# A change to a kernel

A Trainium2 kernel in Tile for eight cores. Each change is traced through the code before it is run; then its result is given, and at the end why.

## The inputs

From the reference program:

~~~python
kernel_name = 'mk_sandwich_d1_jaxref_r4_6669b2'
~~~

The reference program's inputs, by name, type and shape, before any split over the cores:

~~~text
L0_attn_x: bfloat16 [8, 512, 256]
L0_attn_w_q: bfloat16 [256, 1024]
L0_attn_w_kv: bfloat16 [256, 2048]
L0_attn_w_out: bfloat16 [1024, 256]
L0_attn_b_out: bfloat16 [256]
L0_attn_scale: bfloat16 [1, 16, 1, 1]
L0_ffn_w1_w: bfloat16 [1024, 256]
L0_ffn_w1_s: bfloat16 [1024]
L0_ffn_w2_w: bfloat16 [1024, 256]
L0_ffn_w2_s: bfloat16 [1024]
L0_ffn_h1_w: bfloat16 [1024, 1024]
L0_ffn_h1_s: bfloat16 [1024]
L0_ffn_h2_w: bfloat16 [1024, 1024]
L0_ffn_h2_s: bfloat16 [1024]
L0_ffn_w3_w: bfloat16 [256, 1024]
L0_ffn_w3_s: bfloat16 [256]
~~~

## The kernel

This version passes the check below.

~~~python
import concourse.bass as bass
from concourse import mybir
from concourse.masks import make_identity
AF = mybir.ActivationFunctionType
ALU = mybir.AluOpType
BF = mybir.dt.bfloat16
F32 = mybir.dt.float32
SHARD = ("core_a", "core_b", "hbm")
ALL = [list(range(8))]
PSUM = bass.MemoryType.PSUM
ENG = mybir.EngineType
def input_shard_spec():
    return {
        "L0_attn_x": (SHARD, None, None),
        "L0_ffn_w1_w": (SHARD, None),
        "L0_ffn_w2_w": (SHARD, None),
        "L0_ffn_h1_w": (SHARD, None),
        "L0_ffn_h2_w": (SHARD, None),
        "L0_ffn_w3_w": (None, SHARD),
    }
def kernel(tc, ins, outs):
    nc = tc.nc
    I = {k.replace("L0_", ""): v[tuple(slice(None) for _ in v.shape)] for k, v in ins.items()}
    out = outs[0]
    from contextlib import ExitStack
    with ExitStack() as ctx:
        cst = ctx.enter_context(tc.tile_pool(name="cst", bufs=1))
        x_sb = cst.tile([128, 4, 256], BF, name="x_sb")
        x_d = I["attn_x"][0].rearrange("(t p) d -> p t d", p=128)
        nc.sync.dma_start(out=x_sb[:, 0:2, :], in_=x_d[:, 0:2, :])
        nc.scalar.dma_start(out=x_sb[:, 2:4, :], in_=x_d[:, 2:4, :])
        wq = cst.tile([128, 2, 1024], BF, name="wq")
        wk = cst.tile([128, 2, 1024], BF, name="wk")
        wv = cst.tile([128, 2, 1024], BF, name="wv")
        wq_d = I["attn_w_q"].rearrange("(k p) n -> p k n", p=128)
        wkv_d = I["attn_w_kv"].rearrange("(k p) n -> p k n", p=128)
        nc.sync.dma_start(out=wq[:, :, 0:512], in_=wq_d[:, :, 0:512])
        nc.scalar.dma_start(out=wk[:, :, 0:512], in_=wkv_d[:, :, 0:512])
        nc.sync.dma_start(out=wv[:, :, 0:512], in_=wkv_d[:, :, 1024:1536])
        nc.sync.dma_start(out=wq[:, :, 512:1024], in_=wq_d[:, :, 512:1024])
        nc.sync.dma_start(out=wk[:, :, 512:1024], in_=wkv_d[:, :, 512:1024])
        nc.sync.dma_start(out=wv[:, :, 512:1024], in_=wkv_d[:, :, 1536:2048])
        raw12 = cst.tile([128, 512], BF, name="raw12")
        rawh1 = cst.tile([128, 1024], BF, name="rawh1")
        rawh2 = cst.tile([128, 1024], BF, name="rawh2")
        raw3 = cst.tile([128, 2, 128], BF, name="raw3")
        nc.sync.dma_start(out=raw12[:, 0:256], in_=I["ffn_w1_w"])
        nc.sync.dma_start(out=raw12[:, 256:512], in_=I["ffn_w2_w"])
        nc.sync.dma_start(out=rawh1[:], in_=I["ffn_h1_w"])
        nc.sync.dma_start(out=rawh2[:], in_=I["ffn_h2_w"])
        nc.sync.dma_start(out=raw3[:], in_=I["ffn_w3_w"].rearrange("(a p) i -> p a i", p=128))
        wo = cst.tile([128, 8, 256], BF, name="wo")
        nc.sync.dma_start(out=wo[:], in_=I["attn_w_out"].rearrange("(k p) n -> p k n", p=128))
        ident = cst.tile([128, 128], BF, name="ident")
        make_identity(nc, ident[:])
        scl = cst.tile([128, 16], BF, name="scl")
        nc.gpsimd.dma_start(out=scl[:], in_=I["attn_scale"].rearrange("a h b c -> (a b c) h").to_broadcast([128, 16]))
        srow = cst.tile([34, 128], BF, name="srow")
        for n, nm in enumerate(("w1_s", "w2_s", "h1_s", "h2_s")):
            nc.sync.dma_start(out=srow[n * 8:n * 8 + 8, :], in_=I["ffn_" + nm].rearrange("(a p) -> a p", p=128))
        nc.sync.dma_start(out=srow[32:34, :], in_=I["ffn_w3_s"].rearrange("(a p) -> a p", p=128))
        bo = cst.tile([128, 256], BF, name="bo")
        nc.gpsimd.memset(bo[:], 0.0)
        nc.sync.dma_start(out=bo[0:1, :], in_=I["attn_b_out"].rearrange("(a n) -> a n", a=1))
        warm = cst.tile([128, 512], BF, name="warm")
        nc.vector.memset(warm[:], 0.0)
        ones1 = cst.tile([128, 128], BF, name="ones1")
        nc.vector.memset(ones1[:], 1.0)
        sel2 = cst.tile([128, 2], BF, name="sel2")
        nc.vector.memset(sel2[:], 0.0)
        nc.vector.memset(sel2[0:64, 0:1], 1.0)
        nc.vector.memset(sel2[64:128, 1:2], 1.0)
        nhalf = cst.tile([128, 4], F32, name="nhalf")
        nc.vector.memset(nhalf[:], -0.5)
        rbs = [cst.tile([128, 4, 128], BF, name=f"rb{i}") for i in range(2)]
        for t in rbs:
            nc.gpsimd.memset(t[:], 0.0)
        V = cst.tile([128, 4, 16, 65], BF, name="V")
        nc.gpsimd.memset(V[:, :, :, 64:65], 1.0)
        selT = cst.tile([128, 4, 128], BF, name="selT")
        G1 = cst.tile([128, 8, 512], BF, name="G1")
        G2 = cst.tile([128, 8, 1024], BF, name="G2")
        G3 = cst.tile([128, 8, 1280], BF, name="G3")
        loc1 = cst.tile([128, 512], BF, name="loc1")
        loc2 = cst.tile([128, 1024], BF, name="loc2")
        loc3 = cst.tile([128, 1280], BF, name="loc3")
        ev = [cst.tile([128, 8, 256], BF, name=f"ev{t}") for t in range(4)]
        ev.append(cst.tile([64, 8, 256], BF, name="ev4"))
        scol = cst.tile([128, 34], F32, name="scol")
        hs1 = cst.tile([128, 8], F32, name="hs1")
        s12 = cst.tile([128, 8], F32, name="s12")
        qk = ctx.enter_context(tc.tile_pool(name="qk", bufs=1))
        wrk = ctx.enter_context(tc.tile_pool(name="wrk", bufs=2))
        sml = ctx.enter_context(tc.tile_pool(name="sml", bufs=4))
        ps = ctx.enter_context(tc.tile_pool(name="ps", bufs=2, space=PSUM))
        evd = nc.dram_tensor("evd", [128, 8, 1024], BF)
        cc = ctx.enter_context(tc.collective(replica_groups=ALL, shared_outs=[G1[:], G2[:], G3[:]] + [e[:] for e in ev] + [evd[:]], sems=9))
        ctx.enter_context(tc.manual_schedule(engines={ENG.PE, ENG.Activation, ENG.DVE, ENG.Pool}))
        nc.scalar.preload_act_table_set("natural_log_exp_and_others")
        def pj(shape, dt, name):
            return ps.tile(shape, dt, name=name, tag="pj", bufs=3)
        def allgather(i, dst, src):
            cc.remote_dma_broadcast_einops(dst[:], src, remote_sem=cc.sems[i], repeat="R p f -> S p R f")
            cc.wait_inc(cc.sems[i], 16, acquire=[dst[:]])
        OT = qk.tile([128, 8, 512], BF, name="OT")
        qh = qk.tile([128, 8, 512], BF, name="qh")
        kh = qk.tile([128, 8, 512], BF, name="kh")
        wps = ps.tile([128, 512], F32, name="wps", tag="O", bufs=1)
        def warmup(n):
            for _ in range(n):
                nc.tensor.matmul(wps[:], lhsT=ones1[:], rhs=warm[:], start=True, stop=True)
        warmup(7)
        xnT = cst.tile([128, 2, 512], BF, name="xnT")
        raws, sqs, rTs, pts = {}, {}, {}, {}
        def Amm(g, i, tag="pj", lo=0, n=512):
            pp, a = i // 2, i % 2
            w = wk if a else wq
            p = 2 * g + pp
            if (a, p) not in pts:
                pts[a, p] = ps.tile([128, 512], F32, name="pt", tag=tag, bufs=3 if tag == "pj" else 2)
            pt = pts[a, p]
            for k in range(2):
                nc.tensor.matmul(pt[:, lo:lo + n], lhsT=w[:, k, p * 128:(p + 1) * 128], rhs=xnT[:, k, lo:lo + n], start=(k == 0), stop=(k == 1))
        def Aev(g, i):
            pp, a = i // 2, i % 2
            p = 2 * g + pp
            pt = pts.pop((a, p))
            raw = wrk.tile([128, 512], BF, name="raw", bufs=8)
            if g >= 1 and i == 3:
                nc.vector.tensor_copy(out=raw[:], in_=pt[:])
            else:
                nc.scalar.copy(raw[:], pt[:])
            raws[a, p] = raw
            sq = wrk.tile([128, 512], BF, name="sq", bufs=5)
            eng = nc.gpsimd if g >= 1 and i in (0, 1) else nc.vector
            eng.tensor_tensor(out=sq[:], in0=raw[:], in1=raw[:], op=ALU.mult)
            sqs[a, p] = sq
        def A(g, i, tag="pj"):
            Amm(g, i, tag)
            Aev(g, i)
        mv = cst.tile([128, 4, 2], F32, name="mv")
        xn = cst.tile([128, 4, 256], BF, name="xn")
        for c in range(2):
            sts = [sml.tile([128, 6], F32, name="st") for _ in range(2)]
            for t in range(2):
                nc.vector.bn_stats(out=sts[t][:], in_=x_sb[:, 2 * c + t, :])
            for t in range(2):
                nc.vector.bn_aggr(out=mv[:, 2 * c + t, :], in_=sts[t][:])
            for t in (2 * c, 2 * c + 1):
                nc.vector.tensor_scalar(out=xn[:, t, :], in0=x_sb[:, t, :], scalar1=mv[:, t, 0:1], scalar2=None, op0=ALU.subtract)
            tp = pj([128, 2, 256], BF, "tpx")
            for t in range(2):
                for k in range(2):
                    nc.tensor.transpose(tp[:, k, t * 128:(t + 1) * 128], xn[:, 2 * c + t, k * 128:(k + 1) * 128], ident[:])
            nc.scalar.copy(xnT[:, :, c * 256:(c + 1) * 256], tp[:])
            if c == 0:
                Amm(0, 0, "S", 0, 256)
                Amm(0, 1, "S", 0, 256)
        var = cst.tile([128, 4, 1], F32, name="var")
        nc.vector.tensor_scalar(out=var[:], in0=mv[:, :, 1:2], scalar1=1e-5, scalar2=None, op0=ALU.add)
        irs2 = cst.tile([128, 4, 1], F32, name="irs2")
        nc.vector.reciprocal(out=irs2[:], in_=var[:])
        rs = cst.tile([128, 4, 1], F32, name="rs")
        nc.scalar.activation(rs[:], var[:], AF.Ln)
        nc.scalar.activation(rs[:], rs[:], AF.Exp, scale=-0.5)
        rsk = cst.tile([128, 4, 1], F32, name="rsk")
        nc.vector.tensor_scalar(out=rsk[:], in0=rs[:], scalar1=1024.0, scalar2=None, op0=ALU.mult)
        for b in range(4):
            nc.vector.tensor_copy(out=selT[:, b, :].rearrange("p (h d) -> p h d", d=64), in_=ident[:, 2 * b:2 * b + 2].unsqueeze(2).to_broadcast([128, 2, 64]))
        esc = cst.tile([128, 16], F32, name="esc")
        rse = cst.tile([128, 4, 16], F32, name="rse")
        def Bss(g):
            ss = pj([128, 4, 8], F32, "ss")
            for pp in range(2):
                for a in range(2):
                    c = a * 4 + pp * 2
                    for t in range(4):
                        nc.tensor.matmul(ss[:, t, c:c + 2], lhsT=sqs[a, 2 * g + pp][:, t * 128:(t + 1) * 128], rhs=sel2[:], start=True, stop=True)
            sm = sml.tile([128, 4, 8], F32, name="sm")
            nc.vector.tensor_tensor(out=sm[:], in0=ss[:], in1=irs2[:].to_broadcast([128, 4, 8]), op=ALU.mult)
            nc.vector.tensor_scalar(out=sm[:], in0=sm[:], scalar1=1e-24, scalar2=None, op0=ALU.max)
            sms[g] = sm
        sms = {}
        def Brs(g):
            sm = sms.pop(g)
            nc.scalar.activation(sm[:], sm[:], AF.Ln, scale=float(2 ** 20))
            r = sml.tile([128, 4, 8], F32, name="r")
            nc.scalar.activation(r[:], sm[:], AF.Exp, scale=-0.5)
            rb = rbs[g % 2]
            nc.vector.tensor_tensor(out=rb[:, :, 0:4], in0=r[:, :, 0:4], in1=rse[:, :, g * 4:(g + 1) * 4], op=ALU.mult)
            nc.vector.tensor_tensor(out=rb[:, :, 4:8], in0=r[:, :, 4:8], in1=rsk[:].to_broadcast([128, 4, 4]), op=ALU.mult)
        def Btr(g):
            rb = rbs[g % 2]
            tr = pj([128, 512], BF, "tr")
            for t in range(4):
                nc.tensor.transpose(tr[:, t * 128:(t + 1) * 128], rb[:, t, :], ident[:])
            rT = wrk.tile([128, 512], BF, name="rT", bufs=2)
            nc.vector.tensor_copy(out=rT[:], in_=tr[:])
            rTs[g] = rT
        def C(g, pp):
            for a, dst in ((0, qh), (1, kh)):
                p = 2 * g + pp
                bc = pj([128, 512], F32, "bc")
                nc.tensor.matmul(bc[:], lhsT=selT[:, a * 2 + pp, :], rhs=rTs[g][:], start=True, stop=True)
                nc.vector.tensor_tensor(out=dst[:, p, :], in0=bc[:], in1=raws[a, p][:], op=ALU.mult)
        vts = {}
        def vmm(hh, t, tag="pj"):
            pt = ps.tile([128, 512], F32, name="pt", tag=tag, bufs=3 if tag == "pj" else 2)
            for k in range(2):
                nc.tensor.matmul(pt[:], lhsT=xnT[:, k, t * 128:(t + 1) * 128], rhs=wv[:, k, hh * 512:(hh + 1) * 512], start=(k == 0), stop=(k == 1))
            vts[hh, t] = pt
        def vev(hh, t):
            dst = V[:, t, hh * 8:(hh + 1) * 8, 0:64]
            src = vts.pop((hh, t))[:].rearrange("p (h d) -> p h d", d=64)
            if hh == 1 or t == 2:
                nc.vector.tensor_scalar(out=dst, in0=src, scalar1=rs[:, t, :], scalar2=None, op0=ALU.mult)
            else:
                nc.scalar.mul(dst, src, rs[:, t, :])
        def vproj(hh, t):
            vmm(hh, t)
            vev(hh, t)
        UN = [(0, 0), (0, 1), (1, 0), (0, 2), (0, 3), (1, 1), (0, 4), (0, 5), (1, 2), (0, 6), (0, 7), (1, 3), (1, 4), (1, 5), (1, 6), (1, 7)]
        PTs, osbs = {}, {}
        def S(n, jj):
            c, p = UN[n]
            if jj == 0:
                PTs[n] = wrk.tile([128, 2, 2, 2, 256], BF, name="PT", bufs=3)
            s = ps.tile([128, 2, 2, 256], F32, name="S", tag="S", bufs=2)
            for j in range(2):
                for hh in range(2):
                    sl = slice(hh * 64, hh * 64 + 64)
                    jt = jj * 2 + j
                    nc.tensor.matmul(s[:, hh, j, :], lhsT=kh[sl, p, jt * 128:(jt + 1) * 128], rhs=qh[sl, p, c * 256:(c + 1) * 256], start=True, stop=True)
            nc.scalar.activation(PTs[n][:, jj], s[:], AF.Exp)
        def AV(n, tag="O"):
            c, p = UN[n]
            PT = PTs.pop(n)
            osb = wrk.tile([128, 2, 128], BF, name="osb")
            O = ps.tile([128, 2, 2, 65], F32, name="O", tag=tag, bufs=1 if tag == "O" else 3)
            for hh in range(2):
                for t in range(2):
                    for j in range(4):
                        nc.tensor.matmul(O[:, hh, t, :], lhsT=PT[:, j // 2, hh, j % 2, t * 128:(t + 1) * 128], rhs=V[:, j, 2 * p + hh, :], start=(j == 0), stop=(j == 3))
            ri = sml.tile([128, 2, 2, 1], F32, name="ri")
            nc.vector.reciprocal(out=ri[:], in_=O[:, :, :, 64:65])
            nc.vector.tensor_tensor(out=osb[:].rearrange("p t (h d) -> p h t d", d=64), in0=O[:, :, :, 0:64], in1=ri[:].to_broadcast([128, 2, 2, 64]), op=ALU.mult)
            osbs[n] = osb
        def TO(n):
            c, p = UN[n]
            osb = osbs.pop(n)
            tp = pj([128, 256], BF, "tpo")
            for t in range(2):
                nc.tensor.transpose(tp[:, t * 128:(t + 1) * 128], osb[:, t, :], ident[:])
            nc.vector.tensor_copy(out=OT[:, p, c * 256:(c + 1) * 256], in_=tp[:])
        def tblocks(dst, blocks):
            tw = pj([128, 1024], BF, "tw")
            n = len(blocks)
            for b, src in enumerate(blocks):
                nc.tensor.transpose(tw[:, b * 128:(b + 1) * 128], src, ident[:])
            nc.vector.tensor_copy(out=dst, in_=tw[:, 0:n * 128])
        def scales():
            ts = pj([128, 34], BF, "ts")
            nc.tensor.transpose(ts[:], srow[:], ident[0:34, 0:34])
            nc.vector.tensor_copy(out=scol[:], in_=ts[:])
            nc.vector.tensor_scalar(out=hs1[:], in0=scol[:, 0:8], scalar1=0.5, scalar2=None, op0=ALU.mult)
            nc.vector.tensor_tensor(out=s12[:], in0=hs1[:], in1=scol[:, 8:16], op=ALU.mult)
            for a in range(2):
                nc.vector.tensor_scalar(out=raw3[:, a, :], in0=raw3[:, a, :], scalar1=scol[:, 32 + a:33 + a], scalar2=None, op0=ALU.mult)
        def W(i):
            if i == 0:
                tblocks(loc1[:], [raw12[:, b * 128:(b + 1) * 128] for b in range(4)])
                allgather(0, G1, loc1[:])
            elif i == 1 or i == 2:
                o = (i - 1) * 512
                tblocks(loc2[:, o:o + 512], [rawh1[:, o + b * 128:o + (b + 1) * 128] for b in range(4)])
                if i == 2:
                    allgather(1, G2, loc2[:])
            elif i == 3:
                tblocks(loc3[:, 0:512], [rawh2[:, b * 128:(b + 1) * 128] for b in range(4)])
            elif i == 4:
                tblocks(loc3[:, 512:1024], [rawh2[:, b * 128:(b + 1) * 128] for b in range(4, 8)])
                tblocks(loc3[:, 1024:1280], [raw3[:, a, :] for a in range(2)])
                allgather(2, G3, loc3[:])
        x2 = cst.tile([128, 4, 256], F32, name="x2")
        xb = cst.tile([128, 4, 256], F32, name="xb")
        xn2T = cst.tile([128, 2, 512], BF, name="xn2T")
        def stats2(srcs, n=2):
            m = sml.tile([128, n, 2], F32, name=f"m{n}")
            sts = [sml.tile([128, 6], F32, name="st") for _ in range(n)]
            for i in range(n):
                nc.vector.bn_stats(out=sts[i][:], in_=srcs[i])
            for i in range(n):
                nc.vector.bn_aggr(out=m[:, i, :], in_=sts[i][:])
            r = sml.tile([128, n, 1], F32, name=f"rst{n}")
            nc.vector.tensor_scalar(out=r[:], in0=m[:, :, 1:2], scalar1=1e-5, scalar2=None, op0=ALU.add)
            nc.gpsimd.tensor_tensor(out=r[:], in0=r[:], in1=nhalf[:, 0:n].unsqueeze(2), op=ALU.pow)
            return m, r
        ys, L = {}, {}
        def OP(c, t):
            if t == 0:
                ys[c] = pj([128, 2, 256], F32, "y")
            y = ys[c]
            for p in range(8):
                nc.tensor.matmul(y[:, t, :], lhsT=OT[:, p, c * 256 + t * 128:c * 256 + (t + 1) * 128], rhs=wo[:, p, :], start=(p == 0), stop=False)
            nc.tensor.matmul(y[:, t, :], lhsT=ones1[:], rhs=bo[:], start=False, stop=True)
        def LN(c, step):
            y = ys[c]
            T = 2 * c
            if step == 0:
                L[c] = stats2([y[:, 0, :], y[:, 1, :]])
            elif step == 1:
                m, r = L[c]
                for t in range(2):
                    nc.vector.scalar_tensor_tensor(out=x2[:, T + t, :], in0=y[:, t, :], scalar=r[:, t, :], in1=x_sb[:, T + t, :], op0=ALU.mult, op1=ALU.add)
                mr = sml.tile([128, 2, 1], F32, name="mr")
                nc.vector.tensor_tensor(out=mr[:], in0=m[:, :, 0:1], in1=r[:], op=ALU.mult)
                m2, r2 = stats2([x2[:, T, :], x2[:, T + 1, :]])
                L[c] = (mr, m2, r2)
            elif step == 2:
                mr, m2, r2 = L[c]
                nb = sml.tile([128, 2, 1], F32, name="nb")
                nc.vector.scalar_tensor_tensor(out=nb[:], in0=m2[:, :, 0:1], scalar=-1.0, in1=r2[:], op0=ALU.mult, op1=ALU.mult)
                xn2 = wrk.tile([128, 2, 256], BF, name="xn2")
                if c == 1:
                    nc.scalar.activation(xn2[:, 0, :], x2[:, T, :], AF.Identity, scale=r2[:, 0, :], bias=nb[:, 0, :])
                for t in range(c, 2):
                    nc.vector.tensor_scalar(out=xn2[:, t, :], in0=x2[:, T + t, :], scalar1=r2[:, t, :], scalar2=nb[:, t, :], op0=ALU.mult, op1=ALU.add)
                for t in range(2):
                    nc.gpsimd.tensor_tensor(out=xb[:, T + t, :], in0=x2[:, T + t, :], in1=mr[:, t, :].to_broadcast([128, 256]), op=ALU.subtract)
                L[c] = xn2
            else:
                xn2 = L[c]
                tp = pj([128, 2, 256], BF, "tp2")
                for t in range(2):
                    for k in range(2):
                        nc.tensor.transpose(tp[:, k, t * 128:(t + 1) * 128], xn2[:, t, k * 128:(k + 1) * 128], ident[:])
                nc.scalar.copy(xn2T[:, :, c * 256:(c + 1) * 256], tp[:])
        h = [[[cst.tile([128, 256], BF, name=f"h{l}_{c}_{m}") for m in range(8)] for c in range(2)] for l in range(2)]
        h.append(h[0])
        def w12(c, m):
            cs = slice(c * 256, (c + 1) * 256)
            if m % 2 == 0:
                z = ps.tile([128, 2, 256], F32, name="zz", tag="S", bufs=2)
            else:
                z = pj([128, 2, 256], F32, "zz")
            z1, z2 = z[:, 0, :], z[:, 1, :]
            for k in range(2):
                nc.tensor.matmul(z1, lhsT=G1[:, m, k * 128:(k + 1) * 128], rhs=xn2T[:, k, cs], start=(k == 0), stop=(k == 1))
            for k in range(2):
                nc.tensor.matmul(z2, lhsT=G1[:, m, 256 + k * 128:256 + (k + 1) * 128], rhs=xn2T[:, k, cs], start=(k == 0), stop=(k == 1))
            th = wrk.tile([128, 256], F32, name="th", bufs=3)
            nc.scalar.activation(th[:], z1, AF.Tanh, scale=hs1[:, m:m + 1])
            if m % 2 == 0:
                u = wrk.tile([128, 256], F32, name="u", bufs=3)
                nc.vector.scalar_tensor_tensor(out=u[:], in0=th[:], scalar=1.0, in1=z1, op0=ALU.add, op1=ALU.mult)
                nc.vector.scalar_tensor_tensor(out=h[0][c][m][:], in0=z2, scalar=s12[:, m:m + 1], in1=u[:], op0=ALU.mult, op1=ALU.mult)
            else:
                z2s = wrk.tile([128, 256], BF, name="z2s", bufs=2)
                nc.scalar.mul(z2s[:], z2, s12[:, m:m + 1])
                ub = wrk.tile([128, 256], BF, name="ub", bufs=2)
                nc.vector.scalar_tensor_tensor(out=ub[:], in0=th[:], scalar=1.0, in1=z1, op0=ALU.add, op1=ALU.mult)
                nc.vector.tensor_tensor(out=h[0][c][m][:], in0=z2s[:], in1=ub[:], op=ALU.mult)
        def hid(l, c, ms, lo=0, n=256):
            G = G2 if l == 1 else G3
            ms = list(ms)
            zs = {}
            def mm(m, ks):
                if m not in zs:
                    zs[m] = pj([128, n], F32, "z")
                for k in ks:
                    nc.tensor.matmul(zs[m][:], lhsT=G[:, m, k * 128:(k + 1) * 128], rhs=h[l - 1][c][k][:, lo:lo + n], start=(k == 0), stop=(k == 7))
            for m in ms:
                if m == 0 and len(ms) > 1:
                    mm(0, range(7))
                    mm(1, range(7))
                    mm(0, [7])
                elif m == 1 and 0 in ms:
                    mm(1, [7])
                else:
                    mm(m, range(8))
                col = 8 + l * 8 + m
                nc.scalar.activation(h[l][c][m][:, lo:lo + n], zs[m][:], AF.Gelu, scale=scol[:, col:col + 1])
        fin = cst.tile([128, 4, 256], BF, name="fin")
        yy = {}
        TILES = [(0, 128), (128, 128), (256, 128), (384, 64), (448, 64)]
        def w3(i):
            lo, n = TILES[i]
            t, o = lo // 128, lo % 128
            yy[i] = ps.tile([128, 256], F32, name="y3", tag="S", bufs=2)
            for k in range(8):
                nc.tensor.matmul(yy[i][o:o + n, :], lhsT=h[2][t // 2][k][:, lo % 256:lo % 256 + n], rhs=G3[:, k, 1024:1280], start=(k == 0), stop=(k == 7))
        def fin_ln(i):
            lo, n = TILES[i]
            t, o = lo // 128, lo % 128
            P = slice(o, o + n)
            y = yy[i][P, :]
            st = sml.tile([128, 6], F32, name="st")
            nc.vector.bn_stats(out=st[P], in_=y)
            m = sml.tile([128, 2], F32, name="m1")
            nc.vector.bn_aggr(out=m[P], in_=st[P])
            r = sml.tile([128, 1], F32, name="rst1")
            nc.vector.tensor_scalar(out=r[P], in0=m[P, 1:2], scalar1=1e-5, scalar2=None, op0=ALU.add)
            nc.gpsimd.tensor_tensor(out=r[P], in0=r[P], in1=nhalf[P, 0:1], op=ALU.pow)
            tmp = wrk.tile([128, 256], F32, name="tmp")
            nc.vector.tensor_scalar(out=tmp[P], in0=y, scalar1=m[P, 0:1], scalar2=None, op0=ALU.subtract)
            nc.vector.scalar_tensor_tensor(out=fin[P, t, :], in0=tmp[P], scalar=r[P], in1=xb[P, t, :], op0=ALU.mult, op1=ALU.add)
        def send(i):
            lo, n = TILES[i]
            t, o = lo // 128, lo % 128
            P = slice(o, o + n)
            e = ev[i][0:n]
            cc.remote_dma_broadcast_einops(e, fin[P, t, :], remote_sem=cc.sems[3 + i], repeat="R p f -> S p R f")
            cc.wait_inc(cc.sems[3 + i], 16, acquire=[e])
            nc.sync.dma_start(out=out[:, lo:lo + n, :].rearrange("r p d -> p r d"), in_=e)
        flag = cst.tile([1, 1], mybir.dt.int32, name="flag")
        regs = {}
        def unsafe_flag():
            mx = sml.tile([1, 1], F32, name="mx")
            nc.vector.tensor_reduce(out=mx[:], in_=scl[0:1, :], axis=mybir.AxisListType.X, op=ALU.max)
            nc.vector.tensor_scalar(out=flag[:], in0=mx[:], scalar1=4.0, scalar2=None, op0=ALU.is_gt)
        def load_flag():
            regs["unsafe"] = nc.values_load(flag[0:1, 0:1], min_val=0, max_val=1)
        def max_attention():
            with tc.For_i(0, 8, 1) as i:
                p = bass.ds(i, 1)
                osf = wrk.tile([128, 4, 128], BF, name="osf", tag="raw", bufs=8)
                qc = wrk.tile([128, 512], BF, name="qc", tag="raw", bufs=8)
                nc.vector.tensor_copy(out=qc[:], in_=qh[:, p, :].rearrange("d o i -> d (o i)"))
                kc = wrk.tile([128, 512], BF, name="kc", tag="raw", bufs=8)
                nc.vector.tensor_copy(out=kc[:], in_=kh[:, p, :].rearrange("d o i -> d (o i)"))
                vc = wrk.tile([128, 4, 2, 65], BF, name="vc", bufs=1)
                nc.vector.tensor_copy(out=vc[:], in_=V[:, :, bass.ds(2 * i, 2), :])
                for hh in range(2):
                    sl = slice(hh * 64, hh * 64 + 64)
                    for it in range(4):
                        isl = slice(it * 128, (it + 1) * 128)
                        s = ps.tile([128, 512], F32, name="Sf", tag="S", bufs=2)
                        nc.tensor.matmul(s[:], lhsT=qc[sl, isl], rhs=kc[sl, :], start=True, stop=True)
                        nm = sml.tile([128, 1], F32, name="nm")
                        nc.vector.tensor_reduce(out=nm[:], in_=s[:], axis=mybir.AxisListType.X, op=ALU.max, negate=True)
                        P = wrk.tile([128, 512], BF, name="Pf", tag="raw", bufs=8)
                        nc.scalar.activation(P[:], s[:], AF.Exp, bias=nm[:])
                        tp = pj([128, 512], BF, "tpf")
                        for j in range(4):
                            nc.tensor.transpose(tp[:, j * 128:(j + 1) * 128], P[:, j * 128:(j + 1) * 128], ident[:])
                        PT = wrk.tile([128, 4, 128], BF, name="PTf", tag="sq", bufs=5)
                        nc.vector.tensor_copy(out=PT[:].rearrange("p a b -> p (a b)"), in_=tp[:])
                        O = ps.tile([128, 65], F32, name="Of", tag="O", bufs=1)
                        for j in range(4):
                            nc.tensor.matmul(O[:], lhsT=PT[:, j, :], rhs=vc[:, j, hh, :], start=(j == 0), stop=(j == 3))
                        ri = sml.tile([128, 1], F32, name="rif")
                        nc.vector.reciprocal(out=ri[:], in_=O[:, 64:65])
                        nc.vector.tensor_scalar(out=osf[:, it, sl], in0=O[:, 0:64], scalar1=ri[:], scalar2=None, op0=ALU.mult)
                tp = pj([128, 512], BF, "tpf")
                for it in range(4):
                    nc.tensor.transpose(tp[:, it * 128:(it + 1) * 128], osf[:, it, :], ident[:])
                nc.vector.tensor_copy(out=OT[:, p, :].rearrange("d o i -> d (o i)"), in_=tp[:])
        Amm(0, 0, "S", 256, 256)
        Aev(0, 0)
        Amm(0, 1, "S", 256, 256)
        Aev(0, 1)
        A(0, 2)
        A(0, 3)
        vmm(0, 0, "S")
        vmm(0, 1, "S")
        nc.scalar.activation(esc[:], scl[:], AF.Exp)
        nc.vector.tensor_tensor(out=rse[:], in0=rsk[:].to_broadcast([128, 4, 16]), in1=esc[:].unsqueeze(1).to_broadcast([128, 4, 16]), op=ALU.mult)
        Bss(0)
        Brs(0)
        unsafe_flag()
        vev(0, 0)
        A(1, 0)
        vev(0, 1)
        A(1, 1)
        Btr(0)
        Amm(1, 2)
        C(0, 0)
        Aev(1, 2)
        fill = {
            0: [lambda: C(0, 1), lambda: A(1, 3), lambda: vproj(0, 2)],
            1: [lambda: vproj(0, 3), lambda: Bss(1), lambda: Brs(1)],
            2: [lambda: A(2, 0)],
            3: [lambda: Btr(1), lambda: vproj(1, 0)],
            4: [lambda: C(1, 0), lambda: A(2, 1)],
            5: [lambda: C(1, 1), lambda: A(2, 2)],
            7: [lambda: Bss(2), lambda: Brs(2), lambda: vproj(1, 1)],
            8: [lambda: A(3, 0)],
            9: [lambda: Btr(2), lambda: vproj(1, 2)],
            10: [lambda: C(2, 0), lambda: A(3, 1)],
            11: [lambda: C(2, 1), lambda: A(3, 2)],
            12: [lambda: A(3, 3)],
            13: [lambda: Bss(3), lambda: Brs(3), lambda: vproj(1, 3)],
            6: [lambda: A(2, 3), load_flag],
            14: [lambda: nc.scalar.preload_act_table_set("exp_and_others"), scales],
            15: [lambda: Btr(3)],
            16: [lambda: C(3, 0)],
            17: [lambda: C(3, 1)],
            19: [lambda: W(0)],
            20: [lambda: W(1)],
            21: [lambda: W(2)],
            22: [lambda: W(3)],
            23: [lambda: W(4)],
            24: [lambda: TO(10), lambda: OP(0, 0)],
            25: [lambda: OP(0, 1)],
            26: [lambda: LN(0, 0)],
            28: [lambda: LN(0, 1)],
            30: [lambda: LN(0, 2)],
            31: [lambda: LN(0, 3)],
        }
        for n in range(16):
            S(n, 0)
            if n < 0:
                S(n, 1)
            for f in fill.get(2 * n, ()):
                f()
            if n >= 0:
                S(n, 1)
            if n >= 2 and n != 12:
                TO(n - 2)
            if n >= 1:
                AV(n - 1)
            for f in fill.get(2 * n + 1, ()):
                f()
        AV(15, "pj")
        TO(14)
        w12(0, 0)
        w12(0, 1)
        TO(15)
        w12(0, 2)
        w12(0, 3)
        w12(0, 4)
        nc.scalar.preload_act_table_set("gelu_and_others")
        OP(1, 0)
        w12(0, 5)
        w12(0, 6)
        w12(0, 7)
        OP(1, 1)
        LN(1, 0)
        LN(1, 1)
        hid(1, 0, range(0, 3))
        LN(1, 2)
        hid(1, 0, range(3, 6))
        LN(1, 3)
        hid(1, 0, range(6, 8))
        w12(1, 0)
        for m in range(1, 8):
            w12(1, m)
            hid(2, 0, [m - 1])
        hid(2, 0, [7])
        hid(1, 1, [0, 1], 0, 128)
        w3(0)
        w3(1)
        fin_ln(0)
        send(0)
        fin_ln(1)
        send(1)
        hid(1, 1, range(2, 8), 0, 128)
        hid(2, 1, range(8), 0, 128)
        hid(1, 1, [0, 1], 128, 128)
        w3(2)
        fin_ln(2)
        send(2)
        hid(1, 1, range(2, 8), 128, 128)
        hid(2, 1, range(8), 128, 64)
        hid(2, 1, [0, 1], 192, 64)
        w3(3)
        fin_ln(3)
        send(3)
        hid(2, 1, range(2, 8), 192, 64)
        w3(4)
        fin_ln(4)
        send(4)
        with tc.If(regs["unsafe"] > 0):
            max_attention()
            for c in range(2):
                OP(c, 0)
                OP(c, 1)
                for step in range(4):
                    LN(c, step)
                for m in range(8):
                    w12(c, m)
                hid(1, c, range(8))
                hid(2, c, range(8))
            for i in range(5):
                w3(i)
                fin_ln(i)
            cc.remote_dma_broadcast_einops(evd[:], fin[:].rearrange("p t d -> p (t d)"), remote_sem=cc.sems[8], repeat="R p f -> S p R f")
            cc.wait_inc(cc.sems[8], 16, acquire=[evd[:]])
            for t in range(4):
                nc.sync.dma_start(out=out[:, t * 128:(t + 1) * 128, :].rearrange("r p d -> p r d"), in_=evd[:, :, t * 256:(t + 1) * 256])
~~~

## The check

Each version is built for the chip and then run in the instruction-level simulator with its race detector on. The run must end, and the outputs must be finite and agree with the reference within bounds. A version can fail by a data race, a semaphore race, a deadlock, NaN or inf, wrong values, a read of memory that it has not written, or a refusal by the build. The simulator fills memory that was never written with NaN and refuses most reads of bytes that still belong to an earlier tile. Tile gives a tile its slot at its first write; tiles of one tag take their slots in the order in which the code first writes them, while other ready work may be reordered; a deadlock over slots is found when the kernel is built.

## Change 1, to the kernel above

~~~diff
--- before.py
+++ after.py
@@ -72,9 +72,8 @@
         nc.vector.memset(sel2[64:128, 1:2], 1.0)
         nhalf = cst.tile([128, 4], F32, name="nhalf")
         nc.vector.memset(nhalf[:], -0.5)
-        rbs = [cst.tile([128, 4, 128], BF, name=f"rb{i}") for i in range(2)]
-        for t in rbs:
-            nc.gpsimd.memset(t[:], 0.0)
+        rb0 = cst.tile([128, 4, 128], BF, name="rb0")
+        nc.gpsimd.memset(rb0[:], 0.0)
         V = cst.tile([128, 4, 16, 65], BF, name="V")
         nc.gpsimd.memset(V[:, :, :, 64:65], 1.0)
         selT = cst.tile([128, 4, 128], BF, name="selT")
@@ -85,7 +84,8 @@
         loc2 = cst.tile([128, 1024], BF, name="loc2")
         loc3 = cst.tile([128, 1280], BF, name="loc3")
         ev = [cst.tile([128, 8, 256], BF, name=f"ev{t}") for t in range(4)]
-        ev.append(cst.tile([64, 8, 256], BF, name="ev4"))
+        ev3 = ev[3]
+        ev = [e[:] for e in ev[0:3]] + [ev3[0:64], ev3[64:128]]
         scol = cst.tile([128, 34], F32, name="scol")
         hs1 = cst.tile([128, 8], F32, name="hs1")
         s12 = cst.tile([128, 8], F32, name="s12")
@@ -94,7 +94,7 @@
         sml = ctx.enter_context(tc.tile_pool(name="sml", bufs=4))
         ps = ctx.enter_context(tc.tile_pool(name="ps", bufs=2, space=PSUM))
         evd = nc.dram_tensor("evd", [128, 8, 1024], BF)
-        cc = ctx.enter_context(tc.collective(replica_groups=ALL, shared_outs=[G1[:], G2[:], G3[:]] + [e[:] for e in ev] + [evd[:]], sems=9))
+        cc = ctx.enter_context(tc.collective(replica_groups=ALL, shared_outs=[G1[:], G2[:], G3[:]] + ev[0:3] + [ev3[:], evd[:]], sems=9))
         ctx.enter_context(tc.manual_schedule(engines={ENG.PE, ENG.Activation, ENG.DVE, ENG.Pool}))
         nc.scalar.preload_act_table_set("natural_log_exp_and_others")
         def pj(shape, dt, name):
@@ -186,23 +186,46 @@
             nc.scalar.activation(sm[:], sm[:], AF.Ln, scale=float(2 ** 20))
             r = sml.tile([128, 4, 8], F32, name="r")
             nc.scalar.activation(r[:], sm[:], AF.Exp, scale=-0.5)
-            rb = rbs[g % 2]
+            if g == 0:
+                rb = rb0
+            else:
+                rbt = sml.tile([128, 8, 4], BF, name="rbt")
+                rbt_g[g] = rbt
+                rb = rbt[:].rearrange("p c t -> p t c")
             nc.vector.tensor_tensor(out=rb[:, :, 0:4], in0=r[:, :, 0:4], in1=rse[:, :, g * 4:(g + 1) * 4], op=ALU.mult)
             nc.vector.tensor_tensor(out=rb[:, :, 4:8], in0=r[:, :, 4:8], in1=rsk[:].to_broadcast([128, 4, 4]), op=ALU.mult)
+        rbt_g, bcs = {}, {}
+        rdram = [nc.dram_tensor(f"rdram{g}", [8, 4, 128], BF) for g in range(4)]
         def Btr(g):
-            rb = rbs[g % 2]
-            tr = pj([128, 512], BF, "tr")
-            for t in range(4):
-                nc.tensor.transpose(tr[:, t * 128:(t + 1) * 128], rb[:, t, :], ident[:])
-            rT = wrk.tile([128, 512], BF, name="rT", bufs=2)
-            nc.vector.tensor_copy(out=rT[:], in_=tr[:])
-            rTs[g] = rT
+            if g == 0:
+                tr = pj([128, 512], BF, "tr")
+                for t in range(4):
+                    nc.tensor.transpose(tr[:, t * 128:(t + 1) * 128], rb0[:, t, :], ident[:])
+                rT = wrk.tile([128, 512], BF, name="rT", bufs=1)
+                nc.vector.tensor_copy(out=rT[:], in_=tr[:])
+                rTs[g] = rT
+                return
+            tr = pj([32, 128], BF, "tr")
+            nc.tensor.transpose(tr[:], rbt_g[g][:].rearrange("p c t -> p (c t)"), ident[:])
+            r32 = sml.tile([32, 128], BF, name="r32", bufs=2)
+            nc.vector.tensor_copy(out=r32[:], in_=tr[:])
+            rd = rdram[g]
+            nc.sync.dma_start(out=rd[:, :, :].rearrange("c t p -> (c t) p"), in_=r32[:])
+            bc = wrk.tile([128, 4, 512], BF, name="bcs", bufs=1)
+            for hh in range(2):
+                src = rd[:, :, :].rearrange("(x h) t p -> h x (t p)", h=2)[hh:hh + 1].to_broadcast([64, 4, 512])
+                nc.sync.dma_start(out=bc[hh * 64:hh * 64 + 64], in_=src)
+            bcs[g] = bc
         def C(g, pp):
             for a, dst in ((0, qh), (1, kh)):
                 p = 2 * g + pp
-                bc = pj([128, 512], F32, "bc")
-                nc.tensor.matmul(bc[:], lhsT=selT[:, a * 2 + pp, :], rhs=rTs[g][:], start=True, stop=True)
-                nc.vector.tensor_tensor(out=dst[:, p, :], in0=bc[:], in1=raws[a, p][:], op=ALU.mult)
+                if g == 0:
+                    bc = pj([128, 512], F32, "bc")
+                    nc.tensor.matmul(bc[:], lhsT=selT[:, a * 2 + pp, :], rhs=rTs[g][:], start=True, stop=True)
+                    src = bc[:]
+                else:
+                    src = bcs[g][:, a * 2 + pp, :]
+                nc.vector.tensor_tensor(out=dst[:, p, :], in0=src, in1=raws[a, p][:], op=ALU.mult)
         vts = {}
         def vmm(hh, t, tag="pj"):
             pt = ps.tile([128, 512], F32, name="pt", tag=tag, bufs=3 if tag == "pj" else 2)
@@ -219,7 +242,7 @@
         def vproj(hh, t):
             vmm(hh, t)
             vev(hh, t)
-        UN = [(0, 0), (0, 1), (1, 0), (0, 2), (0, 3), (1, 1), (0, 4), (0, 5), (1, 2), (0, 6), (0, 7), (1, 3), (1, 4), (1, 5), (1, 6), (1, 7)]
+        UN = [(0, 0), (0, 1), (1, 0), (1, 1), (0, 2), (0, 3), (1, 2), (0, 4), (0, 5), (0, 6), (0, 7), (1, 3), (1, 4), (1, 5), (1, 6), (1, 7)]
         PTs, osbs = {}, {}
         def S(n, jj):
             c, p = UN[n]
@@ -408,7 +431,7 @@
             lo, n = TILES[i]
             t, o = lo // 128, lo % 128
             P = slice(o, o + n)
-            e = ev[i][0:n]
+            e = ev[i]
             cc.remote_dma_broadcast_einops(e, fin[P, t, :], remote_sem=cc.sems[3 + i], repeat="R p f -> S p R f")
             cc.wait_inc(cc.sems[3 + i], 16, acquire=[e])
             nc.sync.dma_start(out=out[:, lo:lo + n, :].rearrange("r p d -> p r d"), in_=e)
@@ -481,28 +504,25 @@
             1: [lambda: vproj(0, 3), lambda: Bss(1), lambda: Brs(1)],
             2: [lambda: A(2, 0)],
             3: [lambda: Btr(1), lambda: vproj(1, 0)],
-            4: [lambda: C(1, 0), lambda: A(2, 1)],
-            5: [lambda: C(1, 1), lambda: A(2, 2)],
-            7: [lambda: Bss(2), lambda: Brs(2), lambda: vproj(1, 1)],
-            8: [lambda: A(3, 0)],
-            9: [lambda: Btr(2), lambda: vproj(1, 2)],
-            10: [lambda: C(2, 0), lambda: A(3, 1)],
-            11: [lambda: C(2, 1), lambda: A(3, 2)],
-            12: [lambda: A(3, 3)],
-            13: [lambda: Bss(3), lambda: Brs(3), lambda: vproj(1, 3)],
+            4: [lambda: A(2, 1)],
+            5: [lambda: A(2, 2)],
             6: [lambda: A(2, 3), load_flag],
-            14: [lambda: nc.scalar.preload_act_table_set("exp_and_others"), scales],
-            15: [lambda: Btr(3)],
-            16: [lambda: C(3, 0)],
-            17: [lambda: C(3, 1)],
-            19: [lambda: W(0)],
+            7: [lambda: C(1, 0), lambda: Bss(2), lambda: Brs(2)],
+            8: [lambda: C(1, 1), lambda: A(3, 0)],
+            9: [lambda: Btr(2), lambda: A(3, 1)],
+            10: [lambda: vproj(1, 1), lambda: A(3, 2)],
+            11: [lambda: A(3, 3), lambda: vproj(1, 2)],
+            12: [lambda: Bss(3), lambda: Brs(3), lambda: vproj(1, 3)],
+            13: [lambda: C(2, 0), lambda: nc.scalar.preload_act_table_set("exp_and_others")],
+            14: [lambda: Btr(3), lambda: C(2, 1), scales],
+            17: [lambda: C(3, 0)],
+            18: [lambda: C(3, 1), lambda: W(0)],
             20: [lambda: W(1)],
-            21: [lambda: W(2)],
-            22: [lambda: W(3)],
-            23: [lambda: W(4)],
+            22: [lambda: W(2)],
+            23: [lambda: W(3)],
+            26: [lambda: LN(0, 0), lambda: W(4)],
             24: [lambda: TO(10), lambda: OP(0, 0)],
             25: [lambda: OP(0, 1)],
-            26: [lambda: LN(0, 0)],
             28: [lambda: LN(0, 1)],
             30: [lambda: LN(0, 2)],
             31: [lambda: LN(0, 3)],
~~~

### Trace

1. Hunks in order.
(a) `rbs` becomes a single `rb0`, zeroed on Pool.
(b) The `ev4` tile goes. `ev` becomes a list of APs, with entries 3 and 4 being `ev3[0:64]` and `ev3[64:128]`.
(c) `shared_outs` lists `ev[0:3]`, `ev3[:]` and `evd[:]`.
(d) For g>=1, `Brs` writes an `rbt` tile [128,8,4] through a permuted view.
(e) For g>=1, `Btr` does one transpose into [32,128], a copy to `r32`, a DMA to `rdram[g]`, and two broadcast DMAs into `bcs` (bufs=1). `rT` goes to bufs=1.
(f) For g>=1, `C` reads `bcs[g]` instead of PSUM.
(g) `UN` is reordered.
(h) `send` uses `ev[i]` directly.
(i) The `fill` table is rearranged.

2. Names. `rbt_g, bcs = {}, {}` and `rdram` are assigned after `def Brs` but before any call, so the closures find them. No `rbs` use is left. `rb0` has columns 0:8 written by `Brs(0)` and the rest by the memset, so the four g=0 transposes read only written bytes.

3. Index map of the new path. Column c of r is `a * 4 + pp * 2` plus the head h. `rbt` is [p, c, t], and both `rb[:, :, 0:4]` and `rb[:, :, 4:8]` write through `"p c t -> p t c"`, so all 32 columns are filled. The transpose takes [128,32] to [32,128] with a 128x128 identity and bf16 on both sides, which matches the rule that a transpose writes its input dtype. Row c*4+t lands in `rd[c,t,:]`. The read view `"(x h) t p -> h x (t p)"` has h=2 and x=4, so c = 2x+h and x = a*2+pp. For hh=1, x=3 it reads c=7, which is a=1, pp=1, head 1. The destination is partitions 64..127 of `bc`, the second head of the pair. The free index t*128+p is the token. `bcs[g][:, a * 2 + pp, :]` therefore holds what `selT` spread before. The old `rT` was bf16 too and a one-hot matmul kept it, so precision is unchanged.

4. Operand legality. `C` now multiplies two bf16 SBUF tensors, both starting at partition 0, so the Trainium skill's VectorE warning about SBUF inputs in different quadrants does not apply. The DMAs touch SBUF and DRAM only, with no cast. The destination slices `bc[hh * 64:hh * 64 + 64]` are [64,4,512], like the source; only the source repeats elements. `tr` reaches SBUF through a VectorE copy.

5. Does the broadcast read of `rd` wait for its write? Both are `nc.sync.dma_start`. The Trainium skill's DMA page states that two DMAs through one engine are not ordered and that a dependent one must wait on the first's completion semaphore. That wait can only come from the dependency tracking, which covers RAW by access history and generates the semaphores. `rd` is an `nc.dram_tensor` named in both DMAs with overlapping ranges. Each g has its own tensor, so no WAR arises. The printed lines add no manual ordering; the tracker must cover this DRAM tensor. This is the riskiest new access, and nothing printed excludes it from tracking.

6. `bcs` has one slot. `Btr(1)` is at fill 3, with reads by `C(1,0)` at 7 and `C(1,1)` at 8. `Btr(2)` at 9 follows them. Its reads are `C(2,0)` at 13 and `C(2,1)` at 14. Fill 14 lists `Btr(3)` before `C(2,1)`: is that a cycle? The first write of the third `bcs` is a DMA on SP, which is not among the manually ordered engines. DVE runs the `r32` copy, then `C(2,1)`, and neither needs the third `bcs`. `C(2,1)` needs only the second `bcs`, whose DMAs came earlier. Its completion frees the slot, and then SP proceeds. `C(3,0)` at 17 waits for that. No cycle forms, because the slot is taken at first write.

7. Producers against the new `UN`. Units 0..3 use p=0,1, written by `C(0,*)`; `C(0,1)` is at fill 0, before S(1,0). Unit 4 is (0,2), and `C(1,0)` comes at the end of trip 3. Unit 5 has p=3, and `C(1,1)` is in trip 4. Unit 7 has p=4, and `C(2,0)` is at the end of trip 6. Unit 8 has p=5, and `C(2,1)` is in trip 7. Unit 9 has p=6, and `C(3,0)` is at the end of trip 8. Unit 10 has p=7, and `C(3,1)` is in trip 9. All in time. All sixteen (c,p) pairs occur once.

8. V. Heads 8..15 are first read by AV(7) in trip 8; `vproj(1,3)`, the last, is at fill 12. `OP(0,0)` at 24 needs the c=0 units 0,1,4,5,7,8,9,10. TO(9) runs in trip 11 and `TO(10)` precedes `OP(0, 0)` in the same fill, with AV(10) in trip 11. Complete.

9. Slots of `raw` (8). g0 and g1 fill eight; `C(0,*)` frees four by fill 0; A(2,0..3) take them at 2,4,5,6. A(3,0) at 8 follows `C(1,0)` and `C(1,1)`, which free four, used at 8..11. `sq` (5): Bss(1) at 1, Bss(2) at 7 and Bss(3) at 12 each come after their four products and before the next group's. `sms` and `r` follow in step.

10. `pj` (3). `y` is taken at fill 24 and read last in `LN(0, 1)` at 28. Between lie two `tw` of `W(4)` and the `tpo` of TO(11), three tiles. With strict rotation the third would want `y`'s slot, while DVE would reach TO(11)'s copy before LN(0,1): a cycle. But slots come from a free pool; the first `tw` is copied out by DVE in `tblocks` before TO(11)'s copy, so its slot serves the `tpo`. No stall for ever.

11. Activation tables. `Brs(3)` with Ln is at fill 12, and the preload of `exp_and_others` is at 13. Up to the preload of `gelu_and_others`, later functions include Exp, copies and then Tanh, which the Trainium skill lists in that set. `scales` at 14 precedes W(4), which transposes the scaled `raw3`, and precedes the first `w12`.

12. Weight gathers. W(0) at 18, W(1) 20, W(2) 22, W(3) 23, W(4) 26. Each `loc` is fully written before its `allgather`: `loc3` gets 0:512 from W(3) and the rest in W(4).

13. `send`. i=3 uses `fin[0:64]` into `ev3[0:64]`; i=4 uses `fin[64:128]` into `ev3[64:128]`. Shapes are [64,8,256] both times. A peer's broadcast for i=4 may land while this core still reads the one for i=3: the partitions are disjoint, and semaphores `sems[6]` and `sems[7]` are separate, so no bytes are shared. The whole `ev3[:]` is declared shared, and each `acquire=[e]` names its own half.

14. Space. `bcs` adds 4096 bytes; `ev4` (4096), `rb1` (1024) and one `rT` (1024) leave; `rbt` and `r32` are small. The total shrinks.

15. Weighing: no certain fault was found. The remaining risks are the DRAM round trip through `rdram`, closed by access tracking on `rd`, and the split `ev3`, closed by disjoint partitions and separate semaphores. If it fails, a data race on `rd` would be met first. The forecast is a pass.

Verdict before the run: it passes the check (chance of passing: 77 in 100).

### Result

The version passed the check.

## Why change 1 passed

A near version read memory that it had not written, or went out of bounds:

~~~text
concourse.bass_interp.WorkerFailure: Worker process crashed during simulation: 1 (exit code 1), 2 (exit code 1), 3 (exit code 1), 4 (exit code 1), 5 (exit code 1), 6 (exit code 1), 7 (exit code 1), 8 (exit code 1)
Worker 1 raised RuntimeError: Attempt to read data for sbuf tensor kh_184 (id: 41) accessed memory that's uninitialized
(The other workers' errors are in this exception's `raised`, and on stderr.)
~~~

From that version to this one:

~~~diff
--- before.py
+++ after.py
@@ -509,14 +509,13 @@
             6: [lambda: A(2, 3), load_flag],
             7: [lambda: C(1, 0), lambda: Bss(2), lambda: Brs(2)],
-            8: [lambda: C(1, 1), lambda: vproj(1, 1)],
-            9: [lambda: Btr(2), lambda: A(3, 0)],
-            10: [lambda: A(3, 1), lambda: vproj(1, 2)],
-            11: [lambda: A(3, 2)],
-            12: [lambda: A(3, 3), lambda: vproj(1, 3)],
-            13: [lambda: C(2, 0), lambda: Bss(3), lambda: Brs(3)],
-            14: [lambda: C(2, 1), lambda: nc.scalar.preload_act_table_set("exp_and_others"), scales],
-            15: [lambda: Btr(3)],
-            18: [lambda: C(3, 0), lambda: W(0)],
-            19: [lambda: C(3, 1)],
+            8: [lambda: C(1, 1), lambda: A(3, 0)],
+            9: [lambda: Btr(2), lambda: A(3, 1)],
+            10: [lambda: vproj(1, 1), lambda: A(3, 2)],
+            11: [lambda: A(3, 3), lambda: vproj(1, 2)],
+            12: [lambda: Bss(3), lambda: Brs(3), lambda: vproj(1, 3)],
+            13: [lambda: C(2, 0), lambda: nc.scalar.preload_act_table_set("exp_and_others")],
+            14: [lambda: Btr(3), lambda: C(2, 1), scales],
+            17: [lambda: C(3, 0)],
+            18: [lambda: C(3, 1), lambda: W(0)],
             20: [lambda: W(1)],
             22: [lambda: W(2)],
~~~

The place easiest to break is the order of the `C` calls against the units in `UN`. `S(n, 0)` reads `kh[sl, p, ...]` and `qh[sl, p, ...]`, and fill key 2n runs only after it in trip n; key 2n+1 runs at the trip's end. `UN[9]` is `(0, 6)`, so `C(3,0)`, the only writer of slice 6, needs key 17 or less. The passing version has `17: [lambda: C(3, 0)]`, at the end of trip 8.

The near version had `18: [lambda: C(3, 0), lambda: W(0)]`, so `S(9, 0)` came first. The message names `kh` as uninitialized; it does not name the slice, but by the fill keys slice 6 is the only one that a unit reads before its `C` call. The rule comes from the code, and from the check's statement that a version can fail by a read of memory that it has not written: a dependency follows traced order, so a later write cannot serve an earlier read.

The other `C` calls fit: `C(1,0)` at 7, `C(1,1)` at 8, `C(2,0)` at 13, `C(2,1)` at 14 and `C(3,1)` at 18 precede units 4, 5, 7, 8 and 10. In the same edit `A(3,3)` moved to 11, `Brs(3)` to 12 and `Btr(3)` to 14. The kernel before the change had slice 6 ready at key 16, with `(0, 6)` also unit 9.

The DRAM round trip through `rd` raised no report in the simulator; that settles nothing about a chip.

The trace in hindsight. The forecast was right. Step 7 decided it: it places `C(3,0)` "at the end of trip 8", before unit 9, which is the margin the near version lacked.

Step 5 left the DRAM dependency to "the tracker must cover this DRAM tensor", an assumption about the builder; the clean run supports it in the simulator. Step 10 rested on "slots come from a free pool"; the build confirms no deadlock there. Step 15 ranked `rd` as the first risk, while the near version broke at the order checked in step 7.

To carry over. When a change reorders a unit list or moves a producer in a fill table, check for each unit that its producer's key falls before the unit's first read, counting whether the slot runs before or after that read within the trip.
